# A change to a kernel

A Trainium2 kernel in raw Bass. Each change is traced through the code before it is run; then its result is given, and at the end why.

## The inputs

From the reference program:

~~~python
kernel_name = 'mk_gnn_preln_d4_gnn_r8_4cb9cf'
~~~

The reference program's inputs, by name, type and shape:

~~~text
x: float32 [1250, 512]
src: int32 [20000]
dst: int32 [20000]
edge_attr_8: float32 [20000, 8]
node_vec1: float32 [1250, 1]
L0_gnn_f_w1: float32 [64, 16]
L0_gnn_f_b1: float32 [16]
L0_gnn_f_w2: float32 [16, 16]
L0_gnn_f_b2: float32 [16]
L0_gnn_s1_w: float32 [4, 16, 512]
L0_gnn_s1_b: float32 [4, 512]
L0_gnn_b1_w: float32 [4, 16, 512]
L0_gnn_b1_b: float32 [4, 512]
L0_gnn_wq: float32 [4, 512, 512]
L0_gnn_bq: float32 [4, 512]
L0_gnn_wk: float32 [4, 512, 512]
L0_gnn_bk: float32 [4, 512]
L0_gnn_wv: float32 [4, 512, 512]
L0_gnn_bv: float32 [4, 512]
L0_gnn_wo: float32 [4, 512, 512]
L0_gnn_bo: float32 [4, 512]
L0_gnn_s2_w: float32 [4, 16, 512]
L0_gnn_s2_b: float32 [4, 512]
L0_gnn_b2_w: float32 [4, 16, 512]
L0_gnn_b2_b: float32 [4, 512]
L0_gnn_m_w1: float32 [4, 512, 512]
L0_gnn_m_b1: float32 [4, 512]
L0_gnn_m_w2: float32 [4, 512, 512]
L0_gnn_m_b2: float32 [4, 512]
L1_gnn_W1_0: float32 [512, 512]
L1_gnn_W1_1: float32 [512, 512]
L1_gnn_b1: float32 [512]
L1_gnn_gamma: float32 [512]
L1_gnn_beta: float32 [512]
L1_gnn_W2_0: float32 [512, 512]
L1_gnn_W2_1: float32 [512, 512]
L1_gnn_b2: float32 [512]
L2_gnn_Wq: float32 [512, 512]
L2_gnn_bq: float32 [512]
L2_gnn_Wk: float32 [512, 512]
L2_gnn_bk: float32 [512]
L2_gnn_Wv: float32 [512, 512]
L2_gnn_bv: float32 [512]
L2_gnn_Wo: float32 [512, 512]
L2_gnn_bo: float32 [512]
L2_gnn_ln_att_g: float32 [512]
L2_gnn_ln_att_b: float32 [512]
L2_gnn_ln_ff_g: float32 [512]
L2_gnn_ln_ff_b: float32 [512]
L2_gnn_W1: float32 [1024, 512]
L2_gnn_b1: float32 [1024]
L2_gnn_W2: float32 [512, 1024]
L2_gnn_b2: float32 [512]
L3_gnn_W1: float32 [512, 256]
L3_gnn_b1: float32 [256]
L3_gnn_W2: float32 [256, 512]
L3_gnn_b2: float32 [512]
~~~

## The kernel

This version passes the check below. Parts that the changes do not touch are left out, as marked.

~~~python
import numpy as np
import concourse.bass as bass
from concourse import mybir
from contextlib import ExitStack
F32 = mybir.dt.float32
BF16 = mybir.dt.bfloat16
I32 = mybir.dt.int32
U32 = mybir.dt.uint32
ALU = mybir.AluOpType
ACT = mybir.ActivationFunctionType
AX = mybir.AxisListType
N, D, E = 1250, 512, 20000
P, NT = 125, 10
KC = D // 128
EC = E // P
G = 8
NG = EC // G
BH = 8
LAYERS = 4
CHUNKS = [(0, 500), (500, 500), (1000, 250)]
NO_EDGE = -1.0e30
EPS = 1e-5
CD = 16
WP = 3 * BH + 1
SK = 111
BIAS_ROW = 96
CR_ROWS = CD + 2
STACK = [(0, 0, 0), (1, 0, 18), (2, 0, 36), (0, 1, 54), (1, 1, 72), (0, 2, 90)]
HEADROOM = 40.0
COND_GROUP, NORM_GROUP = 3, 6
V_LOOP_STEPS = 41
class At:
    def __init__(self, base, per=0, layer=None):
        self.base, self.per, self.layer = base, per, layer
    def value(self, k):
        return self.base + k if self.layer is None else self.layer * self.per + (self.base + k)
def wait(eng, sem, at, k=0):
    if at.layer is not None:
        assert at.base + k > 0, "a loop's wait must be positive in its first turn"
    if at.base + k > 0:
        eng.wait_ge(sem, at.value(k))
def build(nc, A):
    ctx = ExitStack()
    with ctx:
        WORDS = 53200
        arena = ctx.enter_context(nc.sbuf_tensor("arena", [128, WORDS], F32))
        top = [0]
        def region(words):
            a = top[0]
            top[0] += words
            assert top[0] <= WORDS, top[0]
            return a
        def view(at, rows, *shape):
            ap = arena[0:rows, at:at + int(np.prod(shape))]
            if len(shape) == 2:
                ap = ap.rearrange("p (a b) -> p a b", a=shape[0])
            if len(shape) == 3:
                ap = ap.rearrange("p (a b c) -> p a b c", a=shape[0], b=shape[1])
            return ap
# ... lines 60 to 65 left out
        SMALL = 1500
        X = view(aX, P, NT, D)
        V = view(aV, P, NT, D)
# ... lines 69 to 72 left out
        DENSE = view(aT3, P, NT, N)
        LC = view(aLC, P, 2, N)
        PR = view(aP, P, 2, N)
        PT = view(aPT, P, 2, NT * P)
        W = view(aW, 128, 4, KC * D)
        BIA = [view(aLC, P, N, BH), view(aR, P, N, BH)]
        CR = view(aW + 2 * KC * D, P, 2, N)
        OS = view(aO, P, D)
        r = aR
        CONDS = view(r, SK, N // 2).bitcast(BF16)
        DINVB = view(r, P, N); r += N // 2
        CWR = view(r, SK, 2 * D); r += 2 * D
        CWH, CWM = [view(r + k * D, SK, D).bitcast(BF16) for k in range(2)]; r += 2 * D
        CWS = [view(r + k * D, SK, D).bitcast(BF16) for k in range(2)]; r += 2 * D
        XN = view(r, P, 2, D); r += 2 * D
        Y = view(r, P, 2, D); r += 2 * D
        ATTR = view(r, P, EC * BH); r += EC * BH
        GB = view(r, P, 2, D); r += 2 * D
        NEG = view(r, P, 625); r += 625
        assert r <= aR + BH * N
        s = [region(SMALL)]
        def small(rows, *shape):
            v = view(s[0], rows, *shape)
            s[0] += int(np.prod(shape))
            assert s[0] <= aO + D + SMALL, s[0]
            return v
        IDENT, ONES = small(128, 128), small(128, 128)
        COLB, QBS = small(128, 12), small(128, 4)
        BN, MV = small(P, NT, 6), small(P, NT, 2)
        VARC = small(P, NT)
        STD, RSTD, NMR = small(P, NT), small(P, NT), small(P, NT)
        DEG, FLAG, DINV, DEG1 = small(P, NT), small(P, NT), small(P, NT), small(P, NT)
        PARTM = small(SK, 3)
        BSEL = small(SK, 64).bitcast(BF16)[:, 0:P]
        EPSC = small(128, 1)
        MX, NMX = small(P, 2, BH), small(P, 2)
        DEN, RD = small(P, 2, BH), small(P, 2, BH)
        GMX, GALL, SHIFT, BACK = small(P, 1), small(P, 1), small(P, 1), small(P, 1)
        FRQ = small(64, 5)
        FW1, FW2, FB = small(64, CD), small(CD, CD), small(CD, 2)
        LATE, IDLE = small(P, G), small(P, 1)
        KEYI, WIDX = small(P, EC).bitcast(I32), small(P, EC).bitcast(I32)
        MRG = small(P, 5, G * BH)
        NGRP = small(P, EC)
        e = aV
        KEY, SPARE, KEYC = view(e, P, EC), view(e + EC, P, EC), view(e + 2 * EC, P, EC); e += 3 * EC
        SRC, DST, SRCG, DSTG = [view(e + k * EC, P, EC) for k in range(4)]; e += 4 * EC
        SRCI, DSTI, SRCJ, DSTJ = [view(e + k * EC, P, EC).bitcast(I32) for k in range(4)]; e += 4 * EC
        IDX = view(e, P, EC); e += EC
        CNT = view(e, P, EC); e += EC
        EX = view(e, P, EC * BH); e += EC * BH
        TRI = view(e, P, P); e += P
        TRIB = view(e, P, 64).bitcast(BF16)[:, 0:P]; e += 64
        assert e <= aV + NT * D
        e = aT1
        KEYB = view(e, P, 2, G * P); e += 2 * G * P
        EPART = view(e, P, EC * (WP + 1) // 2).bitcast(BF16).rearrange("p (c w) -> p c w", w=WP + 1); e += EC * (WP + 1) // 2
        EQW = G * (G * P + P)
        EQ = [view(e + k * EQW // 2, P, EQW // 2).bitcast(BF16) for k in range(2)]; e += EQW
        assert e <= aP
        e = aPT
        SUMS = view(e, P, EC, WP); e += EC * WP
        assert e <= aW
        EQD = [view(aP + k * G * P // 2, P, G * P // 2).bitcast(BF16).rearrange("p (c x) -> p c x", c=G) for k in range(2)]
        TMP = view(aP + G * P, P, EC * BH)
        ZERO = view(aW, P, N)
        PHASE = view(aW + N, 64, 2, N)
        CONDF = view(aW + 3 * N, CR_ROWS, N)
        CONDP = view(aW + 4 * N, CR_ROWS, 3 * N // 2).bitcast(BF16).rearrange("p (k n) -> p k n", k=3)
        banks = ctx.enter_context(nc.psum_tensor("banks", [128, 8, 512], F32))
        def bank(b, rows=P, n=512):
            return banks[0:rows, b, 0:n]
        def halves(k):
            return banks[0:P, 3 * k:3 * k + 3, :].rearrange("p b x -> p (b x)").rearrange("p (h x) -> p h x", x=256)[:, 0:5, 0:250]
        def pairs(ap):
            return ap.rearrange("p (h x) -> p h x", x=250)
        cnt_tab = nc.dram_tensor("cnt_tab", [N * N + E, 1], F32)
        bia_tab = nc.dram_tensor("bia_tab", [N * N, BH], F32)
        key_dram = nc.dram_tensor("key_dram", [E], F32)
        dinv_dram = nc.dram_tensor("dinv_dram", [NT, P], F32)
        x_dram = nc.dram_tensor("x_dram", [N, D], F32)
        cnt_rows = cnt_tab[0:N * N, :].rearrange("(t p d) o -> t p (d o)", t=NT, p=P)
        bia_rows = bia_tab[:, :].rearrange("(t p d) h -> t p (d h)", t=NT, p=P)
        x_rows = A["x"].rearrange("(t p) d -> t p d", p=P)
        xs_rows = x_dram[:, :].rearrange("(t p) d -> t p d", p=P)
        out_rows = A["out"].rearrange("(t p) d -> t p d", p=P)
        names = """edges_in noise_in zero_ready cnt_zeroed neg_ready bia_cleared keyc_ready keyc_out keyb_in0 keyb_in1
            consts_ready gmax_ready gmax_all shift_ready exp_ready eq_ready eqd_ready grp_sum sums_out idx_ready
            counted lsum_ready lse_log lse_ready gathered mrg_diff mrg_exp mrg_log mrg_ready scattered
            lc_pre lc_log lc_ready phase_ready emb_ready emb_mm emb_act cond_mm cond_built cond_parts conds_clear
            conds_in cwr_in cws_ready
            x_in res_in0 res_in1 stats_ready std_ready rstd_ready xn_ready cond_ready y_ready yT_ready yT_out
            w0_in w1_in w2_in w3_in col_in gb_in gb_used qbs_ready grp_done out_a out_d upd_done x_upd
            lct_in0 lct_in1 bia_in0 bia_in1 s_done max_ready negmax p_ready t_done t_out_a t_out_d pv_done o_ready oT_done oT_out
            deg_clip deg_sqrt dinv_ready dinv_out dinv_in dense_in dense_ready x_saved c_in0 c_in1 ct_done
            final_ready final_out v_step gate sp_passed""".split()
        S = {n: ctx.enter_context(nc.semaphore(n)) for n in names}
        block = ctx.enter_context(nc.Block())
        timeline = []
        def stage(name, **adds):
            timeline.append((name, adds))
        def norm_stage(name, kind, transposed=True, **more):
            adds = dict(stats_ready=1, std_ready=1, rstd_ready=1, xn_ready=NT, **more)
            if kind != "relu":
                adds.update(y_ready=NT)
            if kind == "cond":
                adds.update(cond_ready=NT)
            if transposed:
                adds.update(yT_ready=NT, yT_out=NT)
            stage(name, **adds)
        def att_stage(name, heads, **more):
            n = heads * NT
            stage(name, s_done=n, max_ready=n, negmax=n, p_ready=n, t_done=n, t_out_a=n, t_out_d=n, pv_done=n,
                  o_ready=NT, oT_done=NT, oT_out=NT, **more)
        stage("start", x_in=16 * NT, cws_ready=1)
        norm_stage("pre0", "relu", transposed=False)
        stage("loop")
# ... lines 190 to 222 left out
        def at(name, layer=None):
            k = order.index(name)
            inside = order.index("loop") < k < order.index("end")
            assert inside == (layer is not None), name
            def get(sem):
                base = sum(a.get(sem, 0) for _, a in timeline[:k])
                if inside:
                    return At(base, per[sem], layer)
                return At(base + (LAYERS - 1) * per[sem] * (k >= order.index("end")))
            return get
        def grp_free(eng, t, g, alternate=True):
            if g < 4:
                return
            if not alternate:
                wait(eng, S["out_a"], t("out_a"), g - 3)
            elif g % 2 == 0:
                wait(eng, S["out_a"], t("out_a"), (g - 4) // 2 + 1)
            else:
                wait(eng, S["out_d"], t("out_d"), (g - 4) // 2 + 1)
        @block.sync
        def _(sp):
            def load(dst, src, name):
                sp.dma_start(dst, src).then_inc(S[name], 16)
            def spread_condition():
                sp.wait_ge(S["cond_parts"], 1)
                sp.wait_ge(S["conds_clear"], 1)
                for part, _, row in STACK:
                    if row < BIAS_ROW < row + CR_ROWS:
                        k = BIAS_ROW - row
                        load(CONDS[row:BIAS_ROW, :], CONDP[0:k, part, :], "conds_in")
                        load(CONDS[BIAS_ROW + 3:SK, :], CONDP[k:CR_ROWS, part, :], "conds_in")
                    else:
                        load(CONDS[row:row + CR_ROWS, :], CONDP[:, part, :], "conds_in")
            def loop_wait(name, at_, k=0):
                wait(sp, S[name], at_, k)
                sp.sem_inc(S["sp_passed"], 1)
            load(PHASE[:, 0, :], A["noise"].to_broadcast([64, N]), "noise_in")
            load(PARTM, A["part_mask"], "noise_in")
            load(CWR, A["cw"][0, 0], "cwr_in")
            load(FW1, A["f_w1"], "noise_in")
            load(FW2, A["f_w2"], "noise_in")
            load(FB, A["f_b"], "noise_in")
            for dst, key in ((SRCI, "src_pc"), (DSTI, "dst_pc"), (SRCJ, "src_cp"), (DSTJ, "dst_cp"), (ATTR, "edge_attr")):
                load(dst, A[key], "edges_in")
            for i in range(NT):
                load(X[:, i, :], x_rows[i], "x_in")
            sp.wait_ge(S["zero_ready"], 1)
            for i in range(NT):
                load(cnt_rows[i], ZERO, "cnt_zeroed")
            load(cnt_tab[N * N:N * N + E, :].rearrange("(p b) o -> p (b o)", p=P), ZERO[:, 0:EC], "cnt_zeroed")
            sp.wait_ge(S["keyc_ready"], 1)
            load(key_dram[:].rearrange("(p c) -> p c", p=P), KEYC, "keyc_out")
            sp.wait_ge(S["keyc_out"], 16)
            kd = key_dram[:].rearrange("(g n) -> g n", g=NG)
            for g in range(NG):
                if g == COND_GROUP + 2:
                    spread_condition()
                if g >= 2:
                    sp.wait_ge(S["eq_ready"], g - 1)
                load(KEYB[:, g % 2, :], kd[g:g + 1, :].to_broadcast([P, G * P]), f"keyb_in{g % 2}")
            sp.wait_ge(S["cnt_zeroed"], 16 * (NT + 1))
            sp.wait_ge(S["conds_in"], 16 * (len(STACK) + 1))
            with sp.Fori(0, LAYERS) as L:
                w0 = A["w0"][bass.ds(L, 1), :, :, :].rearrange("o m p x -> (o m) p x")
                for k in range(3):
                    load(W[:, k, :], w0[k], f"w{k}_in")
                load(COLB, A["colb"][bass.ds(L, 1), :, :].rearrange("o p x -> (o p) x"), "col_in")
                load(W[:, 3, :], w0[3], "w3_in")
                loop_wait("cws_ready", at("n1", L)("cws_ready"))
                load(CWR, A["cw"][bass.ds(L, 1), 1, :, :].rearrange("o p x -> (o p) x"), "cwr_in")
                t = at("att", L)
                sp.wait_ge(S["counted"], 16 * EC)
                sp.wait_ge(S["lse_ready"], 1)
                for i in range(NT):
                    if i >= 2:
                        loop_wait("max_ready", t("max_ready"), 4 * (i - 1))
                    load(LC[:, i % 2, :], cnt_rows[i], f"lct_in{i % 2}")
                    if i == 1:
                        loop_wait("grp_done", t("grp_done"))
# ... lines 302 to 339 left out
            wait(sp, S["out_d"], t("out_d"))
            sp.wait_ge(S["scattered"], 16 * EC)
            for i in range(NT):
                if i >= 2:
# ... lines 344 to 378 left out
        def _(gp):
            gp.memset(ONES, 1.0).then_inc(S["consts_ready"], 1)
            gp.memset(NEG, NO_EDGE).then_inc(S["neg_ready"], 1)
            gp.wait_ge(S["consts_ready"], 1)
            gp.wait_ge(S["neg_ready"], 1)
            gp.affine_select(out=IDENT, in_=ONES, compare_op=ALU.is_equal, fill=0.0, base=0,
                             pattern=[[1, 128]], channel_multiplier=-1).then_inc(S["consts_ready"], 1)
            gp.affine_select(out=TRI, in_=ONES[0:P, 0:P], compare_op=ALU.is_gt, fill=0.0, base=0,
                             pattern=[[1, P]], channel_multiplier=-1).then_inc(S["consts_ready"], 1)
            for k in range(2):
                gp.wait_ge(S["consts_ready"], 3 + k)
                gp.iota(FRQ[32 * k:32 * k + 32, 0:1].bitcast(I32), pattern=[[0, 1]], base=1,
                        channel_multiplier=1).then_inc(S["consts_ready"], 1)
            gp.wait_ge(S["consts_ready"], 5)
            gp.iota(SRCG.bitcast(I32), pattern=[[1, EC]], base=N * N, channel_multiplier=EC).then_inc(S["consts_ready"], 1)
            gp.wait_ge(S["gmax_ready"], 1)
            gp.wait_ge(S["consts_ready"], 6)
            gp.partition_all_reduce(GALL, GMX, P, bass.bass_isa.ReduceOp.max).then_inc(S["gmax_all"], 1)
            gp.wait_ge(S["cnt_zeroed"], 16 * (NT + 1))
            for g in range(NG):
                gp.wait_ge(S["idx_ready"], g + 1)
                gp.wait_ge(S["sums_out"], g + 1)
                if g:
                    gp.wait_ge(S["counted"], 16 * G * g)
                for k in range(G * g, G * g + G):
                    gp.indirect_dma_start(out=cnt_tab[:, :], out_offset=bass.IndirectOffsetOnAxis(ap=WIDX[:, k:k + 1].bitcast(U32), axis=0),
                                          in_=NGRP[:, k:k + 1], in_offset=None, bounds_check=N * N + E - 1, oob_is_err=True,
                                          compute_op=ALU.add).then_inc(S["counted"], 16)
            gp.wait_ge(S["bia_cleared"], 16 * 4)
            gp.wait_ge(S["lse_ready"], 1)
            for g in range(NG):
                if g:
                    gp.wait_ge(S["scattered"], 16 * G * g)
                for k in range(G * g, G * g + G):
                    c = k % G
                    gp.indirect_dma_start(out=MRG[:, 0, c * BH:(c + 1) * BH], out_offset=None, in_=bia_tab[:, :],
                                          in_offset=bass.IndirectOffsetOnAxis(ap=KEYI[:, k:k + 1].bitcast(U32), axis=0)).then_inc(S["gathered"], 16)
                gp.wait_ge(S["mrg_ready"], g + 1)
                for k in range(G * g, G * g + G):
                    c = k % G
                    gp.indirect_dma_start(out=bia_tab[:, :], out_offset=bass.IndirectOffsetOnAxis(ap=WIDX[:, k:k + 1].bitcast(U32), axis=0),
                                          in_=MRG[:, 4, c * BH:(c + 1) * BH], in_offset=None, bounds_check=N * N - 1,
                                          oob_is_err=False).then_inc(S["scattered"], 16)
            gp.wait_ge(S["scattered"], 16 * EC)
        @block.vector
        def _(v):
            mine = [0, None]
            def step(ins):
                mine[0] += 1
                ins.then_inc(S["v_step"], 1)
                v.wait_ge(S["v_step"], mine[0] if mine[1] is None else mine[1] * V_LOOP_STEPS + mine[0])
            def norm(t, src, kind, dst=None, slope=None, source=None):
                if source is not None:
                    v.wait_ge(S["x_in"], 16 * NT)
                    for i in range(NT):
                        o = v.bn_stats(BN[:, i, :], src[:, i, :])
# ... lines 435 to 441 left out
                step(v.reciprocal(RSTD, STD))
                v.scalar_tensor_tensor(NMR, MV[:, :, 0], -1.0, RSTD, ALU.mult, ALU.mult).then_inc(S["rstd_ready"], 1)
                if kind == "relu":
                    return
                if kind == "affine":
                    wait(v, S["gb_in"], t("gb_in"), 32)
                for i in range(NT):
# ... lines 449 to 452 left out
                    if kind == "cond":
                        wait(v, S["cond_ready"], t("cond_ready"), i + 1)
                        b = 2 * (i % 2)
                        v.tensor_tensor(y, XN[:, i % 2, :], bank(b), ALU.mult).then_inc(S["gate"], 1)
                        wait_gate()
                        v.tensor_tensor(y, y, bank(b + 1), ALU.add).then_inc(S["y_ready"], 1)
                    else:
                        v.tensor_tensor(y, XN[:, i % 2, :], GB[:, 0, :], ALU.mult).then_inc(S["gate"], 1)
                        wait_gate()
                        if slope is None:
                            v.tensor_tensor(y, y, GB[:, 1, :], ALU.add).then_inc(S["y_ready"], 1)
                        else:
                            v.tensor_tensor(y, y, GB[:, 1, :], ALU.add).then_inc(S["gate"], 1)
                            wait_gate()
                            v.scalar_tensor_tensor(y, y, slope, y, ALU.mult, ALU.max).then_inc(S["y_ready"], 1)
            gates = [0]
            GATES_PER_LAYER = 2 * NT
            def wait_gate():
                gates[0] += 1
                v.wait_ge(S["gate"], gates[0] if mine[1] is None else mine[1] * GATES_PER_LAYER + gates[0])
# ... lines 473 to 486 left out
            def residual(t, stats=True):
                for i in range(NT):
                    wait(v, S[f"res_in{i % 2}"], t(f"res_in{i % 2}"), 16 * (i // 2 + 1))
                    v.tensor_tensor(X[:, i, :], X[:, i, :], Y[:, i % 2, :], ALU.add).then_inc(S["x_upd"], 1)
                    if i:
                        wait(v, S["x_upd"], t("x_upd"), i)
                        v.bn_stats(BN[:, i - 1, :], X[:, i - 1, :])
                wait(v, S["x_upd"], t("x_upd"), NT)
                step(v.bn_stats(BN[:, NT - 1, :], X[:, NT - 1, :]))
            def qkv(t, scale):
                wait(v, S["col_in"], t("col_in"), 16)
                v.tensor_scalar(QBS, COLB[:, 0:4], scale, None, ALU.mult).then_inc(S["qbs_ready"], 1)
                g = 0
                for j, (a, n) in enumerate(CHUNKS):
# ... lines 501 to 516 left out
            def up(t, cols):
                g = 0
                for j, (a, n) in enumerate(CHUNKS):
                    for m in range(KC):
                        if g % 2:
                            wait(v, S["grp_done"], t("grp_done"), g + 1)
                            v.tensor_scalar(T2[:, m, a:a + n], bank(g % 4, 128, n), cols[:, m:m + 1], 0.0, ALU.add, ALU.max).then_inc(S["out_d"], 1)
                        g += 1
            def take_groups(t, dst, chunks):
                g = 0
                for j, (a, n) in enumerate(CHUNKS):
                    for m in range(chunks):
                        if g % 2:
                            wait(v, S["grp_done"], t("grp_done"), g + 1)
                            v.tensor_copy(dst[:, m, a:a + n], bank(g % 4, 128, n)).then_inc(S["out_d"], 1)
                        g += 1
            splits = [0]
            def split(dst, at_, extra=None):
                wait(v, S["cwr_in"], at_, 16)
                step(v.tensor_copy(CWH, CWR))
                step(v.tensor_tensor(CWR, CWR, CWH, ALU.subtract))
                step(v.tensor_copy(CWM, CWR))
                v.tensor_scalar(dst, CWH, PARTM[:, 0:1], None, ALU.mult)
                step(v.tensor_tensor(CWR, CWR, CWM, ALU.subtract))
                step(v.scalar_tensor_tensor(dst, CWM, PARTM[:, 1:2], dst, ALU.mult, ALU.add))
                v.scalar_tensor_tensor(dst, CWR, PARTM[:, 2:3], dst, ALU.mult, ALU.add).then_inc(S["cws_ready"], 1)
            def cwr(stage_name, layer=None):
                a = at(stage_name, layer)("cws_ready")
                return At(16 * a.base, 16 * a.per, layer)
            def log_counts(t, i, part):
                c = LC[:, i % 2, :]
                if part == 0:
                    wait(v, S[f"lct_in{i % 2}"], t(f"lct_in{i % 2}"), 16 * (i // 2 + 1))
                    v.tensor_scalar(c, c, float(2.0 ** -60), None, ALU.max).then_inc(S["lc_pre"], 1)
                else:
                    wait(v, S["lc_log"], t("lc_log"), i + 1)
                    v.scalar_tensor_tensor(c, c, 1.0e30, c, ALU.mult, ALU.min).then_inc(S["lc_ready"], 1)
            def merge(t, k, part):
                new = ATTR[:, bass.ds(t("gathered").layer * (EC // LAYERS * BH) + k * G * BH, G * BH)]
                if part == 0:
                    wait(v, S["gathered"], t("gathered"), 16 * G * (k + 1))
                    v.tensor_tensor(MRG[:, 1, :], MRG[:, 0, :], new, ALU.max)
                    step(v.tensor_tensor(MRG[:, 2, :], MRG[:, 0, :], new, ALU.min))
                    v.tensor_tensor(MRG[:, 2, :], MRG[:, 2, :], MRG[:, 1, :], ALU.subtract).then_inc(S["mrg_diff"], 1)
                else:
                    wait(v, S["mrg_log"], t("mrg_log"), k + 1)
                    v.tensor_tensor(MRG[:, 4, :], MRG[:, 1, :], MRG[:, 3, :], ALU.add).then_inc(S["mrg_ready"], 1)
            def attention(t, heads, third):
                steps = heads * NT
                def scores_max(n):
# ... lines 567 to 581 left out
                    wait(v, S["max_ready"], t("max_ready"), n + 1)
                    v.tensor_scalar(NMX[:, n % 2:n % 2 + 1], MX[:, i % 2, h:h + 1], -1.0, None, ALU.mult).then_inc(S["negmax"], 1)
                def take_blocks(n):
                    wait(v, S["t_done"], t("t_done"), n + 1)
                    if n >= 2:
                        wait(v, S["pv_done"], t("pv_done"), n - 1)
                    v.tensor_copy(pairs(PT[:, n % 2, :])[:, 0:2, :], halves(n % 2)[:, 0:2, :]).then_inc(S["t_out_d"], 1)
                def take_rows(i):
                    n = heads * (i + 1)
                    wait(v, S["p_ready"], t("p_ready"), n)
                    rd = RD[:, i % 2, 0:heads]
                    step(v.reciprocal(rd, DEN[:, i % 2, 0:heads]))
                    step(v.scalar_tensor_tensor(rd, MX[:, i % 2, 0:heads], 0.1 * NO_EDGE, rd, ALU.is_ge, ALU.mult))
                    wait(v, S["pv_done"], t("pv_done"), n)
                    if i >= 1:
                        wait(v, S["oT_done"], t("oT_done"), i)
                    v.tensor_tensor(OS.rearrange("p (h x) -> p h x", h=heads), bank(6 + i % 2).rearrange("p (h x) -> p h x", h=heads),
                                    rd.unsqueeze(2).to_broadcast([P, heads, D // heads]), ALU.mult).then_inc(S["o_ready"], 1)
                if not third:
                    for part in range(2):
                        for i in range(2):
                            log_counts(t, i, part)
                for n in range(steps + 2):
# ... lines 605 to 609 left out
                        take_rows((n - 2) // heads)
                    if not third and n < steps:
                        i, h = divmod(n, heads)
                        if 1 <= i < NT - 1 and h in (0, 2):
                            log_counts(t, i + 1, h // 2)
                        if n % 8 in (3, 6):
                            merge(t, n // 8, n % 8 // 4)
            v.memset(ZERO, 0.0).then_inc(S["zero_ready"], 1)
            v.memset(EPSC, EPS)
            v.wait_ge(S["consts_ready"], 5)
            step(v.tensor_copy(FRQ[:, 1:2], FRQ[:, 0:1].bitcast(I32)))
            step(v.tensor_scalar(FRQ[:, 1:2], FRQ[:, 1:2], float(np.float32(2.0 * np.pi / 16)), None, ALU.mult))
            step(v.memset(FRQ[:, 2:4], 0.0))
            v.memset(FRQ[32:64, 2:3], 0.25)
            step(v.memset(FRQ[32:64, 3:4], float(np.float32(np.pi / 2))))
            v.wait_ge(S["noise_in"], 16 * 5)
            ph, turns = PHASE[:, 0, :], PHASE[:, 1, :]
            two_pi = 2 * np.pi
            p1 = 6.28125
            p2 = float(np.float32(two_pi - p1))
            step(v.tensor_scalar(ph, ph, FRQ[:, 1:2], None, ALU.mult))
            step(v.tensor_scalar(turns, ph, float(1.0 / two_pi), FRQ[:, 2:3], ALU.mult, ALU.add))
            step(v.tensor_scalar(turns, turns, float(1.5 * 2 ** 23), None, ALU.add))
            step(v.tensor_scalar(turns, turns, float(1.5 * 2 ** 23), None, ALU.subtract))
            for c in (p1, p2, two_pi - p1 - p2):
                step(v.scalar_tensor_tensor(ph, turns, -c, ph, ALU.mult, ALU.add))
            step(v.tensor_scalar(ph, ph, FRQ[:, 3:4], None, ALU.add))
            v.tensor_scalar(ph, ph, 3.1415925, -3.1415925, ALU.min, ALU.max).then_inc(S["phase_ready"], 1)
            v.memset(CONDS, 0.0).then_inc(S["conds_clear"], 1)
            v.memset(BSEL, 0.0)
            step(v.memset(CONDF, 1.0))
            v.memset(BSEL[BIAS_ROW:BIAS_ROW + 3, :], 1.0)
            split(CWS[0], At(0))
            v.wait_ge(S["edges_in"], 16 * 5)
            v.tensor_copy(SRC, SRCI)
            v.tensor_copy(DST, DSTI)
            v.tensor_copy(DSTG, DSTJ)
            step(v.tensor_copy(KEYC, SRCJ))
            v.scalar_tensor_tensor(KEYC, KEYC, float(N), DSTG, ALU.mult, ALU.add).then_inc(S["keyc_ready"], 1)
            step(v.scalar_tensor_tensor(KEY, SRC, float(N), DST, ALU.mult, ALU.add))
            v.tensor_copy(KEYI, KEY)
            v.reduce_max(GMX, ATTR, AX.X).then_inc(S["gmax_ready"], 1)
            v.wait_ge(S["consts_ready"], 6)
            step(v.tensor_copy(SPARE, SRCG.bitcast(I32)))
            v.tensor_tensor(SPARE, SPARE, KEY, ALU.subtract)
            v.wait_ge(S["gmax_all"], 1)
            v.tensor_scalar(BACK, GALL, HEADROOM, None, ALU.subtract)
            v.tensor_scalar(SHIFT, GALL, -1.0, HEADROOM, ALU.mult, ALU.add).then_inc(S["shift_ready"], 1)
            v.wait_ge(S["exp_ready"], 1)
            ex = EX.rearrange("p (c h) -> p c h", h=BH)
# ... lines 660 to 666 left out
            def compare(g):
                v.wait_ge(S[f"keyb_in{g % 2}"], 16 * (g // 2 + 1))
                if g >= 2:
                    v.wait_ge(S["grp_sum"], g - 1)
                q = EQ[g % 2]
                for c in range(G):
                    o = v.tensor_scalar(q[:, c * G * P:(c + 1) * G * P], KEYB[:, g % 2, :], KEY[:, G * g + c:G * g + c + 1], None, ALU.is_equal)
                o.then_inc(S["eq_ready"], 1)
                v.wait_ge(S["eq_ready"], g + 1)
                v.tensor_tensor(EQD[g % 2], q.rearrange("p (c x) -> p c x", c=G)[:, :, 0:P],
                                TRIB.unsqueeze(1).to_broadcast([P, G, P]), ALU.mult).then_inc(S["eqd_ready"], 1)
            def take_sums(g):
                v.wait_ge(S["grp_sum"], g + 1)
# ... lines 680 to 690 left out
            def take_condition():
                for j, (a, n) in enumerate(CHUNKS):
                    v.wait_ge(S["cond_mm"], j + 1)
                    v.tensor_scalar(CONDF[0:CD, a:a + n], bank(4 + j, CD, n), FB[:, 1:2], None, ALU.add).then_inc(S["cond_built"], 1)
                v.wait_ge(S["cond_built"], len(CHUNKS))
                step(v.tensor_copy(CONDP[:, 0, :], CONDF))
                step(v.tensor_tensor(CONDF, CONDF, CONDP[:, 0, :], ALU.subtract))
                step(v.tensor_copy(CONDP[:, 1, :], CONDF))
                step(v.tensor_tensor(CONDF, CONDF, CONDP[:, 1, :], ALU.subtract))
                v.tensor_copy(CONDP[:, 2, :], CONDF).then_inc(S["cond_parts"], 1)
# ... lines 701 to 710 left out
            attr = ATTR.rearrange("p (c h) -> p c h", h=BH)
            v.wait_ge(S["idx_ready"], NG)
            step(v.tensor_tensor(tmp, SUMS[:, :, 0:BH], SUMS[:, :, BH:2 * BH], ALU.add))
            step(v.tensor_tensor(tmp, tmp, SUMS[:, :, 2 * BH:3 * BH], ALU.add))
            v.tensor_scalar(tmp, tmp, float(2.0 ** -62), None, ALU.max).then_inc(S["lsum_ready"], 1)
            v.wait_ge(S["lse_log"], 1)
            step(v.scalar_tensor_tensor(tmp, tmp, BACK, attr, ALU.add, ALU.subtract))
# ... lines 718 to 752 left out
            step(v.reciprocal(DINV, DINV))
            v.tensor_tensor(DINV, DINV, FLAG, ALU.mult).then_inc(S["dinv_ready"], 1)
            t = at("dense")
            v.wait_ge(S["dinv_in"], 16)
            step(v.tensor_scalar(DINVB, DINVB, -1.0, None, ALU.mult))
            for i in range(NT):
                v.scalar_tensor_tensor(DENSE[:, i, :], DENSE[:, i, :], DINV[:, i:i + 1], DINVB, ALU.mult, ALU.mult).then_inc(S["dense_ready"], 1)
            take_groups(at("prop1"), T2, KC)
            update(at("conv1"), V, add=False)
# ... lines 762 to 798 left out
            for i in range(NT):
                wait(v, S["upd_done"], t("upd_done"), i + 1)
                step(v.tensor_tensor(X[:, i, :], X[:, i, :], bank(i % 4), ALU.add))
                v.sem_inc(S["x_upd"], 1)
                v.scalar_tensor_tensor(X[:, i, :], GB[:, 0, :], DEG1[:, i:i + 1], X[:, i, :], ALU.mult, ALU.add).then_inc(S["final_ready"], 1)
        @block.scalar
        def _(act):
# ... lines 806 to 828 left out
            def take_T(t, i):
                wait(act, S["yT_ready"], t("yT_ready"), i + 1)
                act.activation(T1[:, :, i * P:(i + 1) * P], banks[0:128, 4 + i % 2, 0:500].rearrange("p (c x) -> p c x", c=KC), ACT.Copy).then_inc(S["yT_out"], 1)
# ... lines 832 to 851 left out
            def take_groups(t, dst, chunks, func=ACT.Copy, cols=None, every=False):
                g = 0
                for j, (a, n) in enumerate(CHUNKS):
                    for m in range(chunks):
                        if g % 2 == 0 or every:
                            wait(act, S["grp_done"], t("grp_done"), g + 1)
                            if cols is None:
                                o = act.activation(dst[:, m, a:a + n], bank(g % 4, 128, n), func)
                            else:
                                o = act.activation(dst[:, m, a:a + n], bank(g % 4, 128, n), func, bias=cols[:, m:m + 1])
                            o.then_inc(S["out_a"], 1)
                        g += 1
            def attention(t, heads):
                steps = heads * NT
                def log_counts(i):
                    wait(act, S["lc_pre"], t("lc_pre"), i + 1)
                    act.activation(LC[:, i % 2, :], LC[:, i % 2, :], ACT.Ln).then_inc(S["lc_log"], 1)
                def merge(k):
                    wait(act, S["mrg_diff"], t("mrg_diff"), k + 1)
                    act.activation(MRG[:, 3, :], MRG[:, 2, :], ACT.Exp).then_inc(S["mrg_exp"], 1)
                    wait(act, S["mrg_exp"], t("mrg_exp"), k + 1)
                    act.activation(MRG[:, 3, :], MRG[:, 3, :], ACT.Ln, bias=1.0).then_inc(S["mrg_log"], 1)
# ... lines 874 to 887 left out
                                       accum_out=DEN[:, i % 2, h:h + 1]).then_inc(S["p_ready"], 1)
                        if heads == 4 and 1 <= i < NT - 1 and h == 1:
                            log_counts(i + 1)
                        if heads == 4 and n % 8 == 5:
                            merge(n // 8)
                    if n >= 3 and (n - 3) % heads == heads - 1:
                        i = (n - 3) // heads
                        wait(act, S["oT_done"], t("oT_done"), i + 1)
                        act.activation(T1[:, :, i * P:(i + 1) * P], banks[0:128, 6 + i % 2, 0:500].rearrange("p (c x) -> p c x", c=KC), ACT.Copy).then_inc(S["oT_out"], 1)
            act.wait_ge(S["neg_ready"], 1)
            clear = bia_tab[:, :].rearrange("(p a) h -> p (a h)", p=P).rearrange("p (b c) -> p b c", c=625)
            for k in range(4):
                act.dma_start(clear[:, k * 40:(k + 1) * 40, :], NEG.unsqueeze(1).to_broadcast([P, 40, 625])).then_inc(S["bia_cleared"], 16)
            act.wait_ge(S["phase_ready"], 1)
            act.activation(PHASE[:, 0, :], PHASE[:, 0, :], ACT.Sin).then_inc(S["emb_ready"], 1)
            act.wait_ge(S["shift_ready"], 1)
            act.wait_ge(S["edges_in"], 16 * 5)
            act.activation(EX, ATTR, ACT.Exp, bias=SHIFT).then_inc(S["exp_ready"], 1)
            for j, (a, n) in enumerate(CHUNKS):
                act.wait_ge(S["emb_mm"], j + 1)
                act.activation(PHASE[0:CD, 1, a:a + n], bank(4 + j, CD, n), ACT.Silu, bias=FB[:, 0:1]).then_inc(S["emb_act"], 1)
            norm(at("pre0"), X, "relu", dst=X, transposed=False)
            act.wait_ge(S["lsum_ready"], 1)
            act.activation(TMP, TMP, ACT.Ln).then_inc(S["lse_log"], 1)
            with act.Fori(0, LAYERS) as L:
                norm(at("n1", L), X, "cond")
# ... lines 914 to 939 left out
        def _(pe):
            def transposes(t, src, source):
                for i in range(NT):
                    wait(pe, S[source], t(source), i + 1)
                    if i >= 2:
                        wait(pe, S["yT_out"], t("yT_out"), i - 1)
                    row = Y[:, i % 2, :] if src is None else src[:, i, :]
                    for c in range(KC):
                        o = pe.transpose(banks[0:128, 4 + i % 2, c * P:(c + 1) * P], row[:, c * 128:(c + 1) * 128], IDENT[0:P, 0:P])
                    o.then_inc(S["yT_ready"], 1)
# ... lines 950 to 967 left out
            def project(out, w, m, a, n, k=KC, width=D, src=T1):
                for c in range(k):
                    o = pe.matmul(out, w[:, c * width + m * 128:c * width + (m + 1) * 128], src[:, c, a:a + n], start=(c == 0), stop=(c == k - 1))
                return o
            def rows_of(out, i, parts, row, n=D):
                first = True
                for src, w, k in parts:
                    for c in range(k):
                        pe.matmul(out, src[:, c, i * P:(i + 1) * P], w[:, c * n:(c + 1) * n], start=first, stop=False)
                        first = False
                return pe.matmul(out, BSEL, row, start=False, stop=True)
            def T1_chunk(t, name, j):
                a, n = CHUNKS[j]
                wait(pe, S["yT_out"], t("yT_out"), (a + n) // P - NT)
# ... lines 982 to 999 left out
                def scores(n):
                    i, h = divmod(n, heads)
                    if n >= 2:
                        wait(pe, S["t_out_a"], t("t_out_a"), n - 1)
                        wait(pe, S["t_out_d"], t("t_out_d"), n - 1)
                    lo = dh * (h % per_chunk)
                    q, k = T2[lo:lo + dh, h // per_chunk, i * P:(i + 1) * P], T3[lo:lo + dh, h // per_chunk, :]
                    hv = halves(n % 2)
                    for a, w in ((0, 2), (2, 2), (4, 1)):
                        o = pe.matmul(hv[:, a:a + w, :], q, k[:, a * 250:(a + w) * 250], start=True, stop=True)
                    o.then_inc(S["s_done"], 1)
                def turn(n):
                    wait(pe, S["p_ready"], t("p_ready"), n + 1)
                    hv = halves(n % 2)
                    for j in range(NT):
                        o = pe.transpose(hv[:, j // 2, (j % 2) * P:(j % 2 + 1) * P], PR[:, n % 2, j * P:(j + 1) * P], IDENT[0:P, 0:P])
                    o.then_inc(S["t_done"], 1)
                def product(n):
                    i, h = divmod(n, heads)
                    wait(pe, S["t_out_a"], t("t_out_a"), n + 1)
                    wait(pe, S["t_out_d"], t("t_out_d"), n + 1)
                    if h == 0 and i >= 2:
                        wait(pe, S["oT_out"], t("oT_out"), i - 1)
                    for j in range(NT):
                        o = pe.matmul(bank(6 + i % 2)[:, h * dh:(h + 1) * dh], PT[:, n % 2, j * P:(j + 1) * P], V[:, j, h * dh:(h + 1) * dh],
                                      start=(j == 0), stop=(j == NT - 1))
                    o.then_inc(S["pv_done"], 1)
                def turn_rows(i):
                    wait(pe, S["o_ready"], t("o_ready"), i + 1)
                    for c in range(KC):
                        o = pe.transpose(banks[0:128, 6 + i % 2, c * P:(c + 1) * P], OS[:, c * 128:(c + 1) * 128], IDENT[0:P, 0:P])
                    o.then_inc(S["oT_done"], 1)
# ... lines 1032 to 1043 left out
            def update(t, parts, row):
                for i in range(NT):
                    if i >= 4:
                        wait(pe, S["x_upd"], t("x_upd"), i - 3)
                    rows_of(bank(i % 4), i, parts, row).then_inc(S["upd_done"], 1)
            def groups(t, w, chunks, k=KC, width=D, alternate=True):
                g = 0
                for j, (a, n) in enumerate(CHUNKS):
                    T1_chunk(t, "yT_out", j)
                    for m in range(chunks):
                        grp_free(pe, t, g, alternate)
                        project(bank(g % 4, 128, n), w, m, a, n, width=width).then_inc(S["grp_done"], 1)
                        g += 1
            def propagate(t, chunks):
                g = 0
                for j, (a, n) in enumerate(CHUNKS):
                    for m in range(chunks):
                        grp_free(pe, t, g)
                        for s_ in range(NT):
                            o = pe.matmul(bank(g % 4, 128, n), V[:, s_, m * 128:(m + 1) * 128], DENSE[:, s_, a:a + n], start=(s_ == 0), stop=(s_ == NT - 1))
                        o.then_inc(S["grp_done"], 1)
                        g += 1
# ... lines 1066 to 1068 left out
            for g in range(NG):
# ... lines 1070 to 1079 left out
                if g == 0:
                    for j, (a, n) in enumerate(CHUNKS):
                        pe.wait_ge(S["emb_act"], j + 1)
                        pe.matmul(bank(4 + j, CD, n), FW2, PHASE[0:CD, 1, a:a + n], start=True, stop=True).then_inc(S["cond_mm"], 1)
            pe.wait_ge(S["sums_out"], NG)
            pe.wait_ge(S["conds_in"], 16 * (len(STACK) + 1))
            pe.wait_ge(S["consts_ready"], 2)
# ... lines 1087 to 1175 left out
def kernel(**inputs):
# ... lines 1177 to 1181 left out
    def parts(w):
        *lead, k, m = w.shape
        w = w.reshape(*lead, k // 128, 128, m)
        return np.moveaxis(w, -3, -2).reshape(*lead, 128, k // 128 * m)
    def cols(b):
        return np.moveaxis(b.reshape(*b.shape[:-1], -1, 128), -1, -2)
    src, dst = f["src"].reshape(P, EC), f["dst"].reshape(P, EC)
    L0, L1, L2, L3 = (lambda n, k=k: f[f"L{k}_gnn_{n}"] for k in range(4))
    def stacked(weights=None, *biases):
        a = np.zeros((SK, 2 * D), np.float32)
        if weights is not None:
            places = [p for p in range(SK) if not BIAS_ROW <= p < BIAS_ROW + 3]
            a[places] = np.tile(weights, (len(STACK), 1))
        row = np.concatenate(biases)
        a[BIAS_ROW:BIAS_ROW + 3, 0:len(row)] = row
        return a
    def cond_rows(layer, k):
        w = np.concatenate([L0(f"s{k}_w")[layer], L0(f"b{k}_w")[layer]], 1)
        b = np.concatenate([L0(f"s{k}_b")[layer], L0(f"b{k}_b")[layer]])[None]
        one = np.concatenate([np.ones((1, D), np.float32), np.zeros((1, D), np.float32)], 1)
        return np.concatenate([w, b, one])
# ... lines 1203 to 1227 left out
    A = {k: nc.dram_tensor("in_" + k, a.shape, _mybir.dt.from_np(a.dtype), kind="ExternalInput").ap() for k, a in arr.items()}
    A["out"] = nc.dram_tensor("out", (N, D), _mybir.dt.float32, kind="ExternalOutput").ap()
# ... lines 1230 to 1233 left out
~~~

## The check

Each version is built for the chip and then run in the instruction-level simulator with its race detector on. The run must end, and the outputs must be finite and agree with the reference within bounds. A version can fail by a data race, a semaphore race, a deadlock, NaN or inf, wrong values, a read of memory that it has not written, or a refusal by the build. The simulator fills memory that was never written with NaN and refuses most reads of bytes that still belong to an earlier tile.

## Change 1, to the kernel above

~~~diff
--- before.py
+++ after.py
@@ -28,6 +28,8 @@
 STACK = [(0, 0, 0), (1, 0, 18), (2, 0, 36), (0, 1, 54), (1, 1, 72), (0, 2, 90)]
 HEADROOM = 40.0
 COND_GROUP, NORM_GROUP = 3, 6
+CLEAR_STEP, CLEAR_LATE = 5, 14
+CLEARED = CLEAR_STEP * (NG - 2)
 V_LOOP_STEPS = 41
 class At:
     def __init__(self, base, per=0, layer=None):
@@ -156,7 +158,10 @@
         x_rows = A["x"].rearrange("(t p) d -> t p d", p=P)
         xs_rows = x_dram[:, :].rearrange("(t p) d -> t p d", p=P)
         out_rows = A["out"].rearrange("(t p) d -> t p d", p=P)
-        names = """edges_in noise_in zero_ready cnt_zeroed neg_ready bia_cleared keyc_ready keyc_out keyb_in0 keyb_in1
+        def clear_biases(eng, a, n, done):
+            rows = bia_tab[:, :].rearrange("(p a) h -> p (a h)", p=P).rearrange("p (b c) -> p b c", c=625)
+            eng.dma_start(rows[:, a:a + n, :], NEG.unsqueeze(1).to_broadcast([P, n, 625])).then_inc(S[done], 16)
+        names = """ends_in edges_in noise_in zero_ready cnt_zeroed neg_ready bia_cleared bia_cleared_late keyc_ready keyc_out keyb_in0 keyb_in1
             consts_ready gmax_ready gmax_all shift_ready exp_ready eq_ready eqd_ready grp_sum sums_out idx_ready
             counted lsum_ready lse_log lse_ready gathered mrg_diff mrg_exp mrg_log mrg_ready scattered
             lc_pre lc_log lc_ready phase_ready emb_ready emb_mm emb_act cond_mm cond_built cond_parts conds_clear
@@ -243,6 +248,11 @@
         def _(sp):
             def load(dst, src, name):
                 sp.dma_start(dst, src).then_inc(S[name], 16)
+            def zero_counts():
+                sp.wait_ge(S["zero_ready"], 1)
+                for i in range(NT):
+                    load(cnt_rows[i], ZERO, "cnt_zeroed")
+                load(cnt_tab[N * N:N * N + E, :].rearrange("(p b) o -> p (b o)", p=P), ZERO[:, 0:EC], "cnt_zeroed")
             def spread_condition():
                 sp.wait_ge(S["cond_parts"], 1)
                 sp.wait_ge(S["conds_clear"], 1)
@@ -256,20 +266,16 @@
             def loop_wait(name, at_, k=0):
                 wait(sp, S[name], at_, k)
                 sp.sem_inc(S["sp_passed"], 1)
+            for dst, key in ((SRCJ, "src_cp"), (DSTJ, "dst_cp")):
+                load(dst, A[key], "ends_in")
             load(PHASE[:, 0, :], A["noise"].to_broadcast([64, N]), "noise_in")
             load(PARTM, A["part_mask"], "noise_in")
             load(CWR, A["cw"][0, 0], "cwr_in")
             load(FW1, A["f_w1"], "noise_in")
             load(FW2, A["f_w2"], "noise_in")
             load(FB, A["f_b"], "noise_in")
-            for dst, key in ((SRCI, "src_pc"), (DSTI, "dst_pc"), (SRCJ, "src_cp"), (DSTJ, "dst_cp"), (ATTR, "edge_attr")):
+            for dst, key in ((SRCI, "src_pc"), (DSTI, "dst_pc"), (ATTR, "edge_attr")):
                 load(dst, A[key], "edges_in")
-            for i in range(NT):
-                load(X[:, i, :], x_rows[i], "x_in")
-            sp.wait_ge(S["zero_ready"], 1)
-            for i in range(NT):
-                load(cnt_rows[i], ZERO, "cnt_zeroed")
-            load(cnt_tab[N * N:N * N + E, :].rearrange("(p b) o -> p (b o)", p=P), ZERO[:, 0:EC], "cnt_zeroed")
             sp.wait_ge(S["keyc_ready"], 1)
             load(key_dram[:].rearrange("(p c) -> p c", p=P), KEYC, "keyc_out")
             sp.wait_ge(S["keyc_out"], 16)
@@ -280,6 +286,13 @@
                 if g >= 2:
                     sp.wait_ge(S["eq_ready"], g - 1)
                 load(KEYB[:, g % 2, :], kd[g:g + 1, :].to_broadcast([P, G * P]), f"keyb_in{g % 2}")
+                if g == 1:
+                    zero_counts()
+                    for i in range(NT):
+                        load(X[:, i, :], x_rows[i], "x_in")
+                    sp.wait_ge(S["neg_ready"], 1)
+                if g >= 2:
+                    clear_biases(sp, CLEAR_STEP * (g - 2), CLEAR_STEP, "bia_cleared")
             sp.wait_ge(S["cnt_zeroed"], 16 * (NT + 1))
             sp.wait_ge(S["conds_in"], 16 * (len(STACK) + 1))
             with sp.Fori(0, LAYERS) as L:
@@ -404,7 +417,10 @@
                     gp.indirect_dma_start(out=cnt_tab[:, :], out_offset=bass.IndirectOffsetOnAxis(ap=WIDX[:, k:k + 1].bitcast(U32), axis=0),
                                           in_=NGRP[:, k:k + 1], in_offset=None, bounds_check=N * N + E - 1, oob_is_err=True,
                                           compute_op=ALU.add).then_inc(S["counted"], 16)
-            gp.wait_ge(S["bia_cleared"], 16 * 4)
+            for a in range(CLEARED, 160, CLEAR_LATE):
+                clear_biases(gp, a, CLEAR_LATE, "bia_cleared_late")
+            gp.wait_ge(S["bia_cleared"], 16 * (NG - 2))
+            gp.wait_ge(S["bia_cleared_late"], 16 * ((160 - CLEARED) // CLEAR_LATE))
             gp.wait_ge(S["lse_ready"], 1)
             for g in range(NG):
                 if g:
@@ -616,6 +632,10 @@
                             merge(t, n // 8, n % 8 // 4)
             v.memset(ZERO, 0.0).then_inc(S["zero_ready"], 1)
             v.memset(EPSC, EPS)
+            v.wait_ge(S["ends_in"], 16 * 2)
+            v.tensor_copy(DSTG, DSTJ)
+            step(v.tensor_copy(KEYC, SRCJ))
+            v.scalar_tensor_tensor(KEYC, KEYC, float(N), DSTG, ALU.mult, ALU.add).then_inc(S["keyc_ready"], 1)
             v.wait_ge(S["consts_ready"], 5)
             step(v.tensor_copy(FRQ[:, 1:2], FRQ[:, 0:1].bitcast(I32)))
             step(v.tensor_scalar(FRQ[:, 1:2], FRQ[:, 1:2], float(np.float32(2.0 * np.pi / 16)), None, ALU.mult))
@@ -640,12 +660,9 @@
             step(v.memset(CONDF, 1.0))
             v.memset(BSEL[BIAS_ROW:BIAS_ROW + 3, :], 1.0)
             split(CWS[0], At(0))
-            v.wait_ge(S["edges_in"], 16 * 5)
+            v.wait_ge(S["edges_in"], 16 * 3)
             v.tensor_copy(SRC, SRCI)
             v.tensor_copy(DST, DSTI)
-            v.tensor_copy(DSTG, DSTJ)
-            step(v.tensor_copy(KEYC, SRCJ))
-            v.scalar_tensor_tensor(KEYC, KEYC, float(N), DSTG, ALU.mult, ALU.add).then_inc(S["keyc_ready"], 1)
             step(v.scalar_tensor_tensor(KEY, SRC, float(N), DST, ALU.mult, ALU.add))
             v.tensor_copy(KEYI, KEY)
             v.reduce_max(GMX, ATTR, AX.X).then_inc(S["gmax_ready"], 1)
@@ -894,14 +911,10 @@
                         i = (n - 3) // heads
                         wait(act, S["oT_done"], t("oT_done"), i + 1)
                         act.activation(T1[:, :, i * P:(i + 1) * P], banks[0:128, 6 + i % 2, 0:500].rearrange("p (c x) -> p c x", c=KC), ACT.Copy).then_inc(S["oT_out"], 1)
-            act.wait_ge(S["neg_ready"], 1)
-            clear = bia_tab[:, :].rearrange("(p a) h -> p (a h)", p=P).rearrange("p (b c) -> p b c", c=625)
-            for k in range(4):
-                act.dma_start(clear[:, k * 40:(k + 1) * 40, :], NEG.unsqueeze(1).to_broadcast([P, 40, 625])).then_inc(S["bia_cleared"], 16)
             act.wait_ge(S["phase_ready"], 1)
             act.activation(PHASE[:, 0, :], PHASE[:, 0, :], ACT.Sin).then_inc(S["emb_ready"], 1)
             act.wait_ge(S["shift_ready"], 1)
-            act.wait_ge(S["edges_in"], 16 * 5)
+            act.wait_ge(S["edges_in"], 16 * 3)
             act.activation(EX, ATTR, ACT.Exp, bias=SHIFT).then_inc(S["exp_ready"], 1)
             for j, (a, n) in enumerate(CHUNKS):
                 act.wait_ge(S["emb_mm"], j + 1)
~~~

### Trace

1. The diff, hunk by hunk.
 - Constants `CLEAR_STEP, CLEAR_LATE = 5, 14` and `CLEARED = CLEAR_STEP * (NG - 2)`.
 - `clear_biases(eng, a, n, done)`: DMA from `NEG` to `bia_tab`. New semaphores `ends_in`, `bia_cleared_late`.
 - sync: `zero_counts()` wraps the `ZERO` to `cnt_tab` DMAs.
 - sync: `SRCJ`/`DSTJ` are loaded first on `ends_in`; `edges_in` keeps `SRCI`, `DSTI`, `ATTR`. The `X` loads and zeroing leave this spot.
 - sync group loop: zeroing, `X` loads and a `neg_ready` wait at g=1; one clear per g>=2.
 - gpsimd: late clears after the counting loop, and two waits in place of one.
 - vector: the `DSTG`/`KEYC` block moves up behind `ends_in`.
 - vector: the `edges_in` wait becomes 48, and three lines vanish between the `SRC`/`DST` copies and the `KEY` instruction.
 - scalar: the clears and their `neg_ready` wait go; the `edges_in` wait becomes 48.

2. Constants. EC = 20000/125 = 160, NG = 160/8 = 20, CLEARED = 5*18 = 90. `NG` is defined above the new lines. Late starts are 90, 104, 118, 132, 146, and the last piece ends at 160. That is 5 pieces, and (160-90)//14 = 5. Early pieces are 0..5 at g=2, 45..50 at g=11, and 85..90 at g=19. All 160 blocks are covered once, disjointly. Per partition 160*625 = 100000 words, equal to N*N*BH/125.

3. Could a clear race the gather of `bia_tab`? Increments on `bia_cleared` are 18*16 = 288, awaited as `16 * (NG - 2)` = 288. Those on `bia_cleared_late` are 80, awaited as 80. Both waits are full totals, so DMAs sharing one semaphore do no harm. They precede every gather and scatter on gpsimd. `NEG` is written under `neg_ready`; sync waits at g=1, gpsimd waits near its start. Its region overlaps `BIA[1]`, but gpsimd scatters only after both clear waits, and sync has `sp.wait_ge(S["scattered"], 16 * EC)` ahead of the later bias section. Closed by that chain.

4. Is the gpsimd DMA legal? It is fp32 to fp32, SBUF to DRAM, with a zero step only on the source, and each destination element is named once. With 125*14 = 1750 short runs per DMA, nothing in the printed lines forbids it. The names list now has 101 semaphores.

5. Can sync hang? `ends_in` loads need nothing. Vector issues the `ZERO` memset, then waits for 32 on `ends_in`, which two loads supply. `keyc_ready` rises, `keyc_out` reaches 16, and `KEYB` slots 0 and 1 load. At g=1 `zero_ready` is already raised by vector's first instruction, and `neg_ready` comes from gpsimd's second. At g=2 the wait is `eq_ready >= 1`, from `compare(0)`, which needs only `keyb_in0` = 16 and earlier startup work. At g=5 `spread_condition` waits as before. `X` is issued at g=1, before group 6 where `NORM_GROUP` points. At g=19 the wait is `eq_ready >= 18`. No cycle appears. The group-loop driver lines on vector are left out.

6. Do the moved loads reach their readers? `X` is awaited by `v.wait_ge(S["x_in"], 16 * NT)`, with 10 loads giving 160. `ZERO` occupies the first 1250 words of `W`; sync waits 176 on `cnt_zeroed` before the loop loads `W`, and gpsimd waits the same before counting. `edges_in` gets exactly 48, and both printed readers wait for 48. `noise_in` keeps five loads and 80.

7. The moved vector block. `v.tensor_copy(DSTG, DSTJ)` and then `step(v.tensor_copy(KEYC, SRCJ))`: the step increments `v_step` on the second copy and waits for it. Vector is a FIFO, so the first copy is finished once the second has signalled. The `KEYC` instruction then reads both safely. Sync reads `KEYC` after `keyc_ready`. The step count stays the same, and the helper renumbers in issue order. Closed by the `step` inside the block.

8. What did that block do at its old place? Old order: copy `SRC`, copy `DST`, copy `DSTG`, `step(v.tensor_copy(KEYC, SRCJ))`, the `KEYC` instruction, `step(v.scalar_tensor_tensor(KEY, SRC, float(N), DST, ...))`. The step on the `KEYC` copy was the only completion wait between the writes of `SRC`/`DST` and the read by `KEY`. New order:
 `v.wait_ge(S["edges_in"], 16 * 3)`
 `v.tensor_copy(SRC, SRCI)`
 `v.tensor_copy(DST, DSTI)`
 `step(v.scalar_tensor_tensor(KEY, SRC, float(N), DST, ALU.mult, ALU.add))`
 Does anything wait between `DST` and `KEY`? `step` takes an instruction already issued as its argument and waits afterwards, so its wait follows the `KEY` instruction. Neither copy carries an increment. The wait on `edges_in` stands ahead of both copies and orders only the loads.

9. Does queue order on vector close this? The Trainium skill's VectorE page says the drain does not make a same-engine read after write safe: a consumer directly after its writer was measured reading stale trailing columns. A semaphore or an intervening DVE instruction removed that effect. For `DST` no instruction intervenes: 160 fp32 columns written and read by the next instruction. For `SRC` one copy intervenes, but no semaphore orders it. Elsewhere the kernel puts a completion wait between such pairs: the `FRQ` chain, `merge` (where the step on MIN also covers MAX) and `split` all do. So this pair is an unordered write and read of the `DST` words (and of `SRC`), on every schedule.

10. Remaining places. `v.tensor_copy(KEYI, KEY)` follows the step on `KEY`, so it is ordered. `GMX` reads `ATTR`, covered by 48. Scalar's `EX` reads `ATTR` after 48 and `SHIFT` after `shift_ready`. The removed scalar wait on `neg_ready` guarded only its `NEG` reads in the printed lines. `KEYB` reload for g waits until `compare(g-2)` has signalled.

11. Weighing. Clears, counts, moved loads and semaphore totals close. One fault remains, met in startup on every schedule: `KEY` reads `DST` and `SRC` with no completion wait after their writes, since the wait that covered them moved away with the `KEYC` block. The forecast is that the race detector reports a data race on vector at the `KEY` instruction, before any wrong edge key can show in the outputs.

Verdict before the run: it fails with a data race (chance of passing: 5 in 100).

### Result

The version failed with a data race.

~~~text
RaceCondition: Single-core race (core 0)
READ(arena) without proper synchronization with prior op WRITE(arena) which is DVE instruction #31, but this READ is only synchronized with DVE instructions through #29.
Prior Instruction I-2046 : DVE TensorCopy wait:S[edges_in]>=48 out=[dt.float32@arena_set+5600:[[53200, 125], [1, 160]]] in=[dt.int32@arena_set+6240:[[53200, 125], [1, 160]]] 
Current Instruction I-2048 : DVE TensorScalarPtr out=[dt.float32@arena_set+5120:[[53200, 125], [1, 160]]] in=[dt.float32@arena_set+5600:[[53200, 125], [1, 160]], 1250, dt.float32@arena_set+5760:[[53200, 125], [1, 160]]] op0=AluOpType.mult reverse0=False op1=AluOpType.add reverse1=False apply_transpose=False is_tensor_scalar_addr=False is_scalar_tensor_tensor=True is_tensor_tensor_scan=False negate_second_output=False  update:S[v_step]++1
~~~

## Trying a fix

Steps 8 and 9 found this fault. The message names its `SRC` half: DVE #31, I-2046, writes words from 5600 with no completion wait before I-2048, the `KEY` instruction; synchronization reaches only #29. One `step` on the `DST` copy covers both queued copies.

~~~diff
--- before.py
+++ after.py
@@ -663,5 +663,5 @@
             v.wait_ge(S["edges_in"], 16 * 3)
             v.tensor_copy(SRC, SRCI)
-            v.tensor_copy(DST, DSTI)
+            step(v.tensor_copy(DST, DSTI))
             step(v.scalar_tensor_tensor(KEY, SRC, float(N), DST, ALU.mult, ALU.add))
             v.tensor_copy(KEYI, KEY)
~~~

The wait on `v_step` now stands after both copies and before `KEY`, as the moved `KEYC` step did. It adds one startup step; `V_LOOP_STEPS` counts only the loop and `step` numbers itself, so later totals should follow. The main risk is a second fault the first one hid, likely in left-out startup lines that leaned on the old order. The clear totals of 288 and 80 still match their waits. Chance of passing: 88 in 100.

The patched version passed the check.

The run confirms that one completion wait after the `DST` copy clears the race on `SRC` and on `DST`, and that the check finds no second fault behind it; the patched version was not run on a chip. The patch cures the fault and keeps every part of the change. It gives up only the queueing of `KEY` directly behind the copies. The forecast's remark on left-out startup lines was a guess, and the run bore out none of that risk.

## Why change 1 failed

The deciding rule is in the Trainium skill's VectorE page: the drain after an instruction does not make a same-engine read after write safe. Before the change, the wait of `step(v.tensor_copy(KEYC, SRCJ))` stood behind both copies and ahead of `KEY`.

Chip harm is not settled. The page measured stale tails and `[P,1]` scalars, and found one intervening instruction enough, which `SRC` has. `DST` has none, but its full 160-column read was not run on a chip.

The trace in hindsight. Steps 8 and 9 decided it, and they hold: step 8 compared the old and new order, and step 9 refused queue order as a substitute for a completion wait. The recount agrees: 18 early clears give 288, 5 late ones give 80, `edges_in` gives 48, and the names total 101.

Step 9 puts `DST` first, whereas the message reports the `SRC` write; the step named both. The patched version differs from the failing one only by the added `step`, so in the simulator the new clears, moved loads and semaphore totals hold. Step 5 left the group driver on vector open as left-out lines; the passing run shows no hang there.

To carry over. When a block is moved or removed on the Vector or the Scalar queue, check whether a completion wait inside it also covered writes issued before its old place, and whether their next reader still has a wait after those writes.
